# A change to a kernel

A Trainium2 kernel in raw Bass. Each change is traced through the code before it is run; then its result is given, and at the end why.

## The inputs

From the reference program:

~~~python
kernel_name = 'mk_macaron_d1_jaxref_r4_99d15d'
~~~

The reference program's inputs, by name, type and shape:

~~~text
L0_attn_x: float32 [8, 512, 256]
L0_attn_Wq: float32 [256, 256]
L0_attn_Wk: float32 [256, 256]
L0_attn_Wv: float32 [256, 512]
L0_attn_Wg: float32 [256, 512]
L0_attn_Wgk: float32 [256, 4]
L0_attn_bgk: float32 [4]
L0_attn_Wo: float32 [512, 256]
L0_attn_gnorm_w: float32 [128]
L0_ffn_router_w: float32 [256, 8]
L0_ffn_router_b: float32 [8]
L0_ffn_sw1: float32 [256, 512]
L0_ffn_sb1: float32 [512]
L0_ffn_sw2: float32 [512, 256]
L0_ffn_sb2: float32 [256]
L0_ffn_rw1: float32 [8, 256, 512]
L0_ffn_rb1: float32 [8, 512]
L0_ffn_rw2: float32 [8, 512, 256]
L0_ffn_rb2: float32 [8, 256]
~~~

## The kernel

This version passes the check below. Parts that the changes do not touch are left out, as marked.

~~~python
from contextlib import ExitStack
import numpy as np
import concourse.bass as bass
from concourse import mybir
P = 128
F32 = mybir.dt.float32
F32R = mybir.dt.float32r
BF16 = mybir.dt.bfloat16
U32 = mybir.dt.uint32
ALU = mybir.AluOpType
ACT = mybir.ActivationFunctionType
AX_X = mybir.AxisListType.X
T = 4096
D = 256
TILES = T // P
GT = 4
G = TILES // GT
GN = GT * P
# ... lines 19 to 21 left out
E = 8
# ... lines 23 to 46 left out
        self.cycle, self.at = cycle + at // CYCLE, at % CYCLE
        self.half = self.at == CYCLE - 1
        self.number = CYCLE * self.cycle + self.at
        self.tiles = GT // 2 if self.half else GT
# ... lines 51 to 54 left out
        self.cols = GT * FULL + GT // 2 * self.of_its_kind if self.half else GT * self.of_its_kind
# ... lines 56 to 58 left out
    for at in range(first, CYCLE):
        run(Job(0, at))
    with eng.Fori(1, HALVES - 1) as cycle:
        for at in range(CYCLE):
            run(Job(cycle, at))
    for at in range((HALVES - 1) * CYCLE, last):
# ... lines 65 to 70 left out
B = 8
NH, DK, DV = 4, 64, 128
WALL = 2 * NH * DK + 2 * NH * DV
GLN = 16.0
# ... lines 75 to 81 left out
def constants(nc, k, dram):
    with ExitStack() as ctx:
        small_in = ctx.enter_context(nc.semaphore("small_in"))
        zeroed = ctx.enter_context(nc.semaphore("zeroed"))
        built = ctx.enter_context(nc.semaphore("built"))
        turned = ctx.enter_context(nc.semaphore("turned"))
        b1_rows = ctx.enter_context(nc.sbuf_tensor("b1_rows", [NX * KH, P], F32))
        ps = ctx.enter_context(nc.psum_tensor("const_ps", [P, 512], F32))
        sb2 = ctx.enter_context(nc.sbuf_tensor("sb2_rows", [P, D], F32))
        all_ones = ctx.enter_context(nc.sbuf_tensor("all_ones", [P, E, E], F32))
        earlier = ctx.enter_context(nc.sbuf_tensor("earlier_f", [P, P], F32))
        router_split = ctx.enter_context(nc.semaphore("router_split"))
# ... lines 94 to 102 left out
        def _(act):
# ... lines 104 to 109 left out
            act.dma_start(sb2[:, :], dram["sb2"].rearrange("(o d) -> o d", o=1).to_broadcast([P, D])).then_inc(small_in, 16)
            act.wait_ge(small_in, 80)
        @block.gpsimd
        def _(pool):
            pool.memset(k.ident[:, :], 0.0).then_inc(zeroed, 1)
# ... lines 115 to 156 left out
        def _(pe):
            pe.wait_ge(built, 3)
            pe.wait_ge(small_in, 80)
            pe.transpose(ps[:, 0:NX * KH], b1_rows[:, :], k.ident[0:NX * KH, 0:NX * KH]).then_inc(turned, 1)
        @block.vector
        def _(dve):
# ... lines 163 to 173 left out
            dve.tensor_copy(k.b1[:, :, :], ps[:, 0:NX * KH].rearrange("p (x c) -> p x c", x=NX)).then_inc(built, 1)
            dve.tensor_scalar(k.half_sb2[:, :], sb2[:, :], 0.5, None, ALU.mult).then_inc(built, 1)
class Weights:
    def __init__(self, nc, ctx, name):
        def sb(n, shape, dt=F32):
            return ctx.enter_context(nc.sbuf_tensor(f"{name}_{n}", shape, dt))
        def sem(n):
            return nc.alloc_semaphore(f"{name}_{n}")
# ... lines 182 to 187 left out
    def w1_high(self, act, n):
        act.wait_ge(self.w1_loaded, 16 * n + 16)
        act.activation(self.w1_hi[:, :, :], self.w1_in[:, :, :], ACT.Copy).then_inc(self.w1_hi_done, 1)
    def w2_high(self, act, n):
        act.wait_ge(self.w2_loaded, 16 * n + 16)
        act.activation(self.w2_hi[:, :, :], self.w2_in[:, :, :], ACT.Copy).then_inc(self.w2_hi_done, 1)
    def w1_low(self, dve, n):
        dve.wait_ge(self.w1_hi_done, n + 1)
        dve.tensor_tensor(self.w1_lo[:, :, :], self.w1_in[:, :, :], self.w1_hi[:, :, :].bitcast(F32),
                          ALU.subtract).then_inc(self.w1_split, 1)
    def w2_low(self, dve, n):
        dve.wait_ge(self.w2_hi_done, n + 1)
        dve.tensor_tensor(self.w2_lo[:, :, :], self.w2_in[:, :, :], self.w2_hi[:, :, :].bitcast(F32),
                          ALU.subtract).then_inc(self.w2_split, 1)
def ffn(nc, k, dram, w, name, end):
    with ExitStack() as ctx:
        def sem(n):
            return nc.alloc_semaphore(f"{name}_{n}")
        def sb(n, shape, dt=F32):
            return ctx.enter_context(nc.sbuf_tensor(f"{name}_{n}", shape, dt))
        h32 = sb("h32", [P, KH, GN])
        h_hi = sb("h_hi", [P, KH, GN], F32R)
        with ExitStack() as early:
            early_bufs = [early.enter_context(nc.sbuf_tensor(f"{name}_early{n}", [P, width], F32))
# ... lines 212 to 238 left out
        TE = TILES * E
        logits, best, next_best, probs = (area(early_bufs[2], n * TE, TILES, E) for n in range(4))
        tie, rest = (area(early_bufs[3], n * TE, TILES, E) for n in range(2))
# ... lines 242 to 287 left out
        def bank(at, c, width=GN):
            return hid_ps[:, (KH * at + c) % HB, 0:width]
# ... lines 290 to 302 left out
        def _(pool):
            for n, part in enumerate(PARTS):
                wait_apart(pool, k, agg_done, n + 1)
                pool.tensor_scalar(var_eps[:, part, :], mean_var[:, part, :, 1], EPS, None, ALU.add).then_inc(eps_done, 1)
                pool.tensor_scalar(shift[:, part, :], mean_var[:, part, :, 0], -1.0, None, ALU.mult).then_inc(eps_done, 1)
                pool.wait_ge(eps_done, 2 * n + 1)
                half = k.neg_half[:, 0:GT].unsqueeze(1).to_broadcast([P, part.stop - part.start, GT])
                pool.tensor_tensor(rstd[:, part, :], var_eps[:, part, :], half, ALU.pow).then_inc(rstd_done, 1)
                pool.wait_ge(eps_done, 2 * n + 2)
                pool.wait_ge(rstd_done, n + 1)
                pool.tensor_tensor(shift[:, part, :], shift[:, part, :], rstd[:, part, :], ALU.mult).then_inc(shift_done, 1)
# ... lines 314 to 340 left out
        def _(sp):
# ... lines 342 to 357 left out
            def load_b2(j, e, reuse):
                if reuse:
                    sp.wait_ge(out_taken, GT * (SH + j.number - CYCLE + 1))
                sp.dma_start(b2_in[j.at][:, :], dram["rb2"][bass.ds(e, 1)].to_broadcast([P, D])).then_inc(b2_loaded[j.at], 16)
# ... lines 362 to 381 left out
        def _(act):
# ... lines 383 to 391 left out
            def x_high(g):
                act.wait_ge(x_turned, g + 1)
                act.activation(xT(0, g), turn_bufs(g)[:, :, :], ACT.Copy).then_inc(hi_done, 1)
# ... lines 395 to 400 left out
            def hidden(bias, i, at, reuse, width=GN):
                for c in range(KH):
# ... lines 403 to 405 left out
                    act.activation(h32[:, c, 0:width], bank(at, c, width), ACT.Gelu, bias=bias(c)).then_inc(gelu_done, 1)
            def high(i, reuse, width=GN):
                for c in range(KH):
# ... lines 409 to 413 left out
                    act.activation(h_hi[:, c, 0:width], h32[:, c, 0:width], ACT.Copy).then_inc(h_hi_done, 1)
# ... lines 415 to 432 left out
            def logits_copy(q):
                act.wait_ge(logits_routed, q + 1)
                act.activation(routed[q], routed_ps[q], ACT.Copy).then_inc(logits_copied, 1)
# ... lines 436 to 469 left out
        def _(dve):
# ... lines 471 to 482 left out
            def x_low(g):
                dve.wait_ge(hi_done, g + 1)
                dve.tensor_tensor(xT(1, g), turn_bufs(g)[:, :, :], xT(0, g).bitcast(F32), ALU.subtract).then_inc(lo_done, 1)
            def low(i, width=GN):
                for c in range(KH):
                    dve.wait_ge(h_hi_done, KH * i + c + 1)
                    dve.tensor_tensor(h_lo[:, c, 0:width], h32[:, c, 0:width], h_hi[:, c, 0:width].bitcast(F32),
                                      ALU.subtract).then_inc(h_split, 1)
            def job_low(j):
                dve.wait_ge(jobT_hi_done, j.number + 1)
                width = j.width
                dve.tensor_tensor(jobT_lo[:, :, 0:width], turn_ps[:, :, 0:width], jobT_hi[:, :, 0:width].bitcast(F32),
                                  ALU.subtract).then_inc(job_split, 1)
            def base(g):
                dve.wait_ge(out_taken, GT * g + GT)
                xg = k.x[:, bass.ds(GT * g, GT), :]
                dve.tensor_tensor(xg, xg, k.half_sb2[:, :].unsqueeze(1).to_broadcast([P, GT, D]), ALU.add).then_inc(based, 1)
# ... lines 500 to 507 left out
            def take(j, reuse):
# ... lines 509 to 512 left out
                for a in range(n // 2):
                    dve.wait_ge(out_done, GT * (SH + j.number) + share * (2 * a + 2))
                    dve.tensor_tensor(rows_out[:, 2 * a:2 * a + 2, :], out_ps[:, a, :].rearrange("p (t d) -> p t d", t=2),
                                      b2_in[j.at][:, :].unsqueeze(1).to_broadcast([P, 2, D]), ALU.add).then_inc(out_taken, 2 * share)
# ... lines 517 to 554 left out
            def highest(out, of, n):
                link(dve.tensor_reduce(top[:, n, :], of[:, :, :], AX_X, ALU.max))
                if n == 0:
                    dve.tensor_tensor(probs[:, :, :], of[:, :, :], by_token(top[:, n, :]), ALU.subtract).then_inc(exp_in, 1)
# ... lines 559 to 831 left out
class Combine:
# ... lines 833 to 876 left out
    def rows(self, dve):
        self.gated(dve, 0)
    def rest(self, dve):
        for g in range(1, G):
            self.gated(dve, g)
class AttentionStart:
    def __init__(self, nc, ctx, k, dram):
        def sb(n, shape, dt=F32):
            return ctx.enter_context(nc.sbuf_tensor(f"attn_{n}", shape, dt))
        def sem(n):
            return ctx.enter_context(nc.semaphore(f"attn_{n}"))
# ... lines 888 to 891 left out
        self.wo_in, self.wo_scaled = sb("wo_in", [P, NH, D]), sb("wo_scaled", [P, NH, D])
# ... lines 893 to 899 left out
        self.loaded, self.wo_scaled_done = sem("loaded"), sem("wo_scaled_done")
# ... lines 901 to 942 left out
    def weights(self, sp):
# ... lines 944 to 948 left out
        sp.dma_start(self.wo_in[:, :, :], dram["Wo"].rearrange("(h p) d -> p h d", p=P)).then_inc(self.loaded, 16)
        sp.dma_start(self.gnorm[:, :], dram["gnorm_w"].rearrange("(p o) -> p o", o=1)).then_inc(self.loaded, 16)
        sp.dma_start(self.wgk[:, :, :], dram["Wgk"].rearrange("(k p) h -> p k h", p=P)).then_inc(self.loaded, 16)
        sp.dma_start(self.bgk[:, :], dram["bgk"].rearrange("(o h) -> o h", o=1).to_broadcast([P, NH])).then_inc(self.loaded, 16)
# ... lines 953 to 955 left out
    def scalar(self, act):
        for n, part in enumerate((slice(0, 512), slice(512, WALL))):
            act.wait_ge(self.w_in_in[n], 32)
            act.activation(self.w_hi[:, :, part], self.w_in[:, :, part], ACT.Copy).then_inc(self.w_hi_done, 1)
    def gpsimd(self, pool):
        self.rsqrt(pool, 0)
    def split(self, dve):
        dve.wait_ge(self.loaded, 64)
        for h in range(NH):
            last = dve.tensor_scalar(self.wo_scaled[:, h, :], self.wo_in[:, h, :], self.gnorm[:, 0:1], 0.5, ALU.mult, ALU.mult)
        last.then_inc(self.wo_scaled_done, 1)
        for n, (part, done) in enumerate(((slice(0, 512), self.w_ready), (slice(512, WALL), self.vg_w_ready))):
            dve.wait_ge(self.w_hi_done, n + 1)
            dve.tensor_tensor(self.w_lo[:, :, part], self.w_in[:, :, part], self.w_hi[:, :, part].bitcast(F32), ALU.subtract
                              ).then_inc(done, 1)
    def rows(self, dve):
        dve.wait_ge(self.k.based, 1)
# ... lines 973 to 981 stand in the diff
            return ctx.enter_context(nc.semaphore(f"attn_{n}"))
        def sb(n, shape, dt=F32):
            return ctx.enter_context(nc.sbuf_tensor(f"attn_{n}", shape, dt))
        def bank(n):
# ... lines 986 to 992 stand in the diff
        xT_hi, xT_lo = sb("xT_hi", [P, KD, GN], F32R), sb("xT_lo", [P, KD, GN], F32R)
        z = sb("z", [P, GT, NH])
        z_min = sb("z_min", [P, GT, NH])
# ... lines 996 to 1009 stand in the diff
        k_fac = sb("k_fac", [P, NH])
        q_dec = sb("q_dec", [P, 2, 2, P])
        k_dec = sb("k_dec", [P, 2, NH, DK])
        v32 = sb("v32", [P, 2, NH * DV])
# ... lines 1014 to 1032 stand in the diff
        gk_done, z_done, z_abs_done, z_exp_done, z_log_done, z_min_done, log_sig_done, decay_done = (
            sem("gk_done"), sem("z_done"), sem("z_abs_done"), sem("z_exp_done"), sem("z_log_done"), sem("z_min_done"),
            sem("log_sig_done"), sem("decay_done"))
        qk_done, qk_copied = sem("qk_done"), sem("qk_copied")
        k_done, score_done, cum_done, v_done, g_done = (
            sem("k_done"), sem("score_done"), sem("cum_done"), sem("v_done"), sem("g_done"))
        cum_copied, cum_exp_done, col_copied, gap_done, gap_exp_done = (
            sem("cum_copied"), sem("cum_exp_done"), sem("col_copied"), sem("gap_done"), sem("gap_exp_done"))
        k_gap_done, k_fac_done, v_copied, tanh_done = sem("k_gap_done"), sem("k_fac_done"), sem("v_copied"), sem("tanh_done")
        q_dec_done, k_dec_done, masked, gated = sem("q_dec_done"), sem("k_dec_done"), sem("masked"), sem("gated")
        s_done, o_done, state_done = sem("s_done"), sem("o_done"), sem("state_done")
# ... lines 1044 to 1051 stand in the diff
        def schedule(eng, slot, drain):
            for c in range(GT):
                slot(0, c, 2)
            with eng.Fori(1, B - 2) as b:
                for c in range(GT):
                    slot(b, c, 2)
            for b in (B - 2, B - 1):
                for c in range(GT):
                    slot(b, c, B - 1 - b)
            drain()
        def before(b, c, back):
            if c >= back:
                return b, c - back
            if isinstance(b, int) and b == 0:
                return None
            return b - 1, c - back + GT
        @block.sync
        def _(sp):
            with sp.Fori(1, B) as b:
                begun.load_outputs(sp, b, True)
        @block.gpsimd
# ... lines 1073 to 1079 stand in the diff
            pool.affine_select(out=causal[:, :], in_=causal[:, :], compare_op=ALU.is_ge, fill=NEVER, base=0,
                               pattern=[[1, P]], channel_multiplier=-1).then_inc(const_ready, 1)
            pool.wait_ge(const_ready, 2)
            def out_rsqrt(b, c):
                n = GT * b + c
                wait_apart(pool, k, sum_done, n + 1)
                pool.tensor_scalar(o_mean[:, :], o_sum[:, :], 1.0 / DV, EPS, ALU.mult, ALU.add).then_inc(mean_done, 1)
                pool.wait_ge(mean_done, n + 1)
                pool.tensor_tensor(o_rstd[:, :], o_mean[:, :], k.neg_half[:, 0:NH], ALU.pow).then_inc(o_rstd_done, 1)
            def slot(b, c, more):
                if before(b, c, 2):
                    out_rsqrt(*before(b, c, 2))
                if c == 1 and more:
                    begun.rsqrt(pool, b + 1)
# ... lines 1094 to 1104 stand in the diff
            def scale(b):
                dve.wait_ge(turned, b)
                begun.scale(dve, b)
            def split(b):
                dve.wait_ge(copied, b + 1)
                if before(b, 0, 1):
# ... lines 1111 to 1113 left out
                dve.tensor_tensor(xT_lo[:, :, :], xT32[:, :, :], xT_hi[:, :, :].bitcast(F32), ALU.subtract).then_inc(split_done, 1)
            def logit(b):
                dve.wait_ge(gk_done, b + 1)
                dve.tensor_tensor(z[:, :, :], k_ps[:, GK:GK + GT * NH].rearrange("p (t h) -> p t h", h=NH),
                                  bgk[:, :].unsqueeze(1).to_broadcast([P, GT, NH]), ALU.add).then_inc(z_done, 1)
                dve.wait_ge(z_done, b + 1)
                dve.scalar_tensor_tensor(out=z_abs[:, :, :], in0=z[:, :, :], scalar=-1.0, in1=z[:, :, :],
                                         op0=ALU.mult, op1=ALU.min).then_inc(z_abs_done, 1)
                dve.tensor_scalar(z_min[:, :, :], z[:, :, :], 0.0, None, ALU.min).then_inc(z_min_done, 1)
            def log_sigmoid(b):
                dve.wait_ge(z_log_done, b + 1)
                dve.wait_ge(z_min_done, b + 1)
                if before(b, 0, 1):
# ... lines 1127 to 1150 stand in the diff
                n = GT * b + c
                dve.wait_ge(cum_exp_done, n + 1)
                if c == 0:
                    dve.wait_ge(qk_copied, 4 * (b + 1))
                if before(b, c, 2):
                    dve.wait_ge(o_done, n - 1)
                for i in range(2):
                    rows = slice(DK * i, DK * i + DK)
                    last = dve.tensor_tensor(q_dec[rows, c % 2, :, :], q_pad[rows, :, i, c * P:(c + 1) * P],
# ... lines 1160 to 1163 left out
                dve.tensor_tensor(k_dec[:, c % 2, :, :], k_ps[:, 0:NH * DK].rearrange("p (h d) -> p h d", h=NH),
                                  k_fac[:, :].unsqueeze(2).to_broadcast([P, NH, DK]), ALU.mult).then_inc(k_dec_done, 1)
# ... lines 1166 to 1171 left out
            def swish(b, c):
                n = GT * b + c
                dve.wait_ge(tanh_done, n + 1)
                if before(b, c, 2):
                    dve.wait_ge(o_gated_done, n - 1)
                dve.scalar_tensor_tensor(out=gate[:, c % 2, :], in0=tanh_g[:, :], scalar=1.0, in1=g_ps[:, :],
                                         op0=ALU.add, op1=ALU.mult).then_inc(gated, 1)
            def update(b, c):
                n = GT * b + c
                dve.wait_ge(o_done, n + 1)
# ... lines 1182 to 1196 stand in the diff
                dve.wait_ge(sq_done, n + 1)
                if before(b, c, 1):
                    dve.wait_ge(mean_done, n)
                dve.tensor_reduce(o_sum[:, :], o_sq[:, :, :], AX_X, ALU.add).then_inc(sum_done, 1)
            def swish_out(b, c):
                dve.tensor_tensor(o32[:, :], o32[:, :], gate[:, c % 2, :], ALU.mult).then_inc(o_swished, 1)
            def norm_out(b, c):
                n = GT * b + c
                dve.wait_ge(o_swished, n + 1)
                dve.wait_ge(o_rstd_done, n + 1)
                if before(b, c, 1):
# ... lines 1208 to 1217 stand in the diff
                xt = k.x[:, n, :]
                dve.tensor_tensor(xt, y_ps[:, 0:D], xt, ALU.add).then_inc(y_added, 1)
            def slot(b, c, more):
                mid, tail = before(b, c, 1), before(b, c, 2)
                if tail:
                    square_sum(*tail)
                    swish_out(*tail)
                if c and more > 1:
                    begun.add_outputs(dve, b + 2, (slice(0, 3), slice(3, 6), slice(6, 8))[c - 1])
# ... lines 1227 to 1230 left out
                if tail:
                    norm_out(*tail)
                if c == 0:
                    log_sigmoid(b)
                    if not before(b, 0, 1):
# ... lines 1236 to 1247 stand in the diff
                    update(*mid)
                if tail:
                    add_out(*tail)
                if c == 0 and more:
                    begun.aggregate(dve, b + 1)
                if c == 3 and more:
                    split(b + 1)
            def drain():
                before_last, last = (B - 1, GT - 2), (B - 1, GT - 1)
                square_sum(*before_last)
                swish_out(*before_last)
# ... lines 1259 to 1268 stand in the diff
            schedule(dve, slot, drain)
        @block.scalar
        def _(act):
            def copy(b):
                act.wait_ge(turned, b + 1)
                if before(b, 0, 1):
                    act.wait_ge(gk_done, b)
                    act.wait_ge(split_done, b)
                act.activation(xT32[:, 0, :], v_ps[:, :], ACT.Copy)
                act.activation(xT32[:, 1, :], g_ps[:, :], ACT.Copy).then_inc(copied, 1)
# ... lines 1279 to 1283 left out
            def qk_copy(b):
                if before(b, 0, 1):
                    act.wait_ge(score_done, GT * b)
# ... lines 1287 to 1299 stand in the diff
                if before(b, c, 2):
                    act.wait_ge(o_done, n - 1)
                act.activation(v32[:, c % 2, :], v_ps[:, :], ACT.Copy).then_inc(v_copied, 1)
                act.wait_ge(cum_done, n + 1)
                if before(b, c, 1):
                    act.wait_ge(gap_done, n)
                act.activation(cum[:, :, :], cum_ps[:, :].rearrange("p (h t) -> p h t", h=NH), ACT.Copy).then_inc(cum_copied, 1)
                act.wait_ge(cum_copied, n + 1)
                if before(b, c, 2):
                    act.wait_ge(state_done, states(*before(b, c, 2)))
                    act.wait_ge(q_dec_done, n - 1)
                act.activation(cum_exp[:, c % 2, :, :], cum[:, :, :], ACT.Exp).then_inc(cum_exp_done, 1)
                act.wait_ge(k_gap_done, n + 1)
                if before(b, c, 1):
# ... lines 1314 to 1320 stand in the diff
                act.activation(gap_exp[:, :, :], gap[:, :, :], ACT.Exp).then_inc(gap_exp_done, 1)
                act.wait_ge(g_done, n + 1)
                if before(b, c, 1):
                    act.wait_ge(gated, n)
                act.activation(tanh_g[:, :], g_ps[:, :], ACT.Tanh, scale=0.5).then_inc(tanh_done, 1)
            def out_copy(b, c):
                n = GT * b + c
                act.wait_ge(o_done, n + 1)
                if before(b, c, 1):
                    act.wait_ge(o_gated_done, n)
                    act.wait_ge(sum_done, n)
# ... lines 1332 to 1343 stand in the diff
                    out_copy(*tail)
                if c == 0:
                    copy(b)
# ... lines 1347 to 1359 stand in the diff
            def product(out, pairs):
                for i, (w, x) in enumerate(pairs):
                    last = pe.matmul(out, w, x, start=(i == 0), stop=(i == len(pairs) - 1))
                return last
            def turn(b):
                pe.wait_ge(xn_done, b + 1)
                if before(b, 0, 1):
# ... lines 1367 to 1372 left out
            def decay_logits(b):
                pe.wait_ge(copied, b + 1)
                if before(b, 0, 1):
                    pe.wait_ge(k_dec_done, GT * b)
                for t in range(GT):
                    last = product(k_ps[:, GK + NH * t:GK + NH * (t + 1)],
                                   [(xT32[:, kd, t * P:(t + 1) * P], wgk[:, kd, :]) for kd in range(KD)])
                last.then_inc(gk_done, 1)
            def qk(b):
                pe.wait_ge(split_done, b + 1)
# ... lines 1383 to 1389 stand in the diff
                toks = slice(c * P, (c + 1) * P)
                return product(out, [(x[:, kd, toks], w[:, kd, at:at + width]) for kd in range(KD)
                                     for x, w in ((xT_hi, w_hi), (xT_hi, w_lo), (xT_lo, w_hi))])
            def front(b, c):
                n = GT * b + c
# ... lines 1395 to 1419 stand in the diff
                for a in range(2):
                    last = product(score_ps[:, 256 * a:256 * a + 256],
                                   [(kT[:, a, c * P:(c + 1) * P], q_pad[:, a, :, c * P:(c + 1) * P])])
# ... lines 1423 to 1425 left out
                rows(g_ps[:, :], b, c, 1024, 512).then_inc(g_done, 1)
            def mid(b, c):
                n = GT * b + c
                pe.wait_ge(v_copied, n + 1)
                pe.wait_ge(k_dec_done, n + 1)
                pe.wait_ge(masked, n + 1)
                if before(b, c, 1):
                    pe.wait_ge(state_done, states(*before(b, c, 1)))
                    pe.wait_ge(o_copied, n)
                if c < GT - 1:
                    for a in range(2):
                        for i in range(2):
                            h = 2 * a + i
                            last = product(s_ps[DK * i:DK * i + DK, a * DV:(a + 1) * DV],
# ... lines 1440 to 1451 stand in the diff
            def turn_out(b, c):
                n = GT * b + c
                pe.wait_ge(o_gated_done, n + 1)
                if before(b, c, 1):
                    pe.wait_ge(y_added, n)
                for h in range(NH):
                    last = pe.transpose(y_ps[:, h * P:(h + 1) * P], o_gated[:, h * DV:(h + 1) * DV], k.ident[:, :])
# ... lines 1459 to 1468 stand in the diff
                    if m:
                        mid(*m)
                    decay_logits(b)
                    qk(b)
                    if m:
                        turn_out(*tail)
                    front(b, 0)
                    if m:
                        project(*tail)
# ... lines 1478 to 1482 left out
                if tail:
                    project(*tail)
                if c == 3 and more:
                    turn(b + 1)
            def drain():
                mid(B - 1, GT - 1)
                for c in (GT - 2, GT - 1):
                    turn_out(B - 1, c)
                    project(B - 1, c)
            turn(0)
# ... lines 1493 to 1499 stand in the diff
        k.xT_hi = early.enter_context(nc.sbuf_tensor(f"{name}_xT_hi", [P, KD, SH * GN], F32R))
        k.xT_lo = early.enter_context(nc.sbuf_tensor(f"{name}_xT_lo", [P, KD, SH * GN], F32R))
        if name == "ffn1":
            k.lane_is = early.enter_context(nc.sbuf_tensor(f"{name}_lane_is", [P, 2, CP, P], BF16))
def expert_layer(nc, k, dram, name, end):
    with nc.cleanup_on_exit():
        with ExitStack() as phase:
            if name == "ffn2":
                k.lane_is = phase.enter_context(nc.sbuf_tensor(f"{name}_lane_is", [P, 2, CP, P], BF16))
# ... lines 1509 to 1513 left out
def macaron(nc, dram):
    k = Core()
    with ExitStack() as ctx:
        def sb(n, shape, dt=F32):
            return ctx.enter_context(nc.sbuf_tensor(n, shape, dt))
        k.x = sb("x", [P, TILES, D])
        k.ident = sb("ident", [P, P])
# ... lines 1521 to 1533 left out
        k.earlier, k.ones_b = sb("earlier", [P, P], BF16), sb("ones_b", [P, P], BF16)
# ... lines 1535 to 1546 left out
        dram["xn_rows"] = nc.dram_tensor("xn_rows", (T, D), F32, kind="Internal").ap()
        dram["slot_y"] = nc.dram_tensor("slot_y", (TOP * T + SLOTS, D), F32, kind="Internal").ap()
        k.passed = ctx.enter_context(nc.semaphore("passed"))
        k.x_in = [ctx.enter_context(nc.semaphore(f"x_in{g}")) for g in range(4)]
        k.ffns = 0
        constants(nc, k, dram)
        with ExitStack() as begin:
            turned_rows(nc, begin, k, "ffn1")
            begun = AttentionStart(nc, begin, k, dram)
# ... lines 1556 to 1566 left out
def kernel(**inputs):
# ... lines 1568 to 1573 left out
    for name, short in _INS.items():
        a = _np.ascontiguousarray(inputs[name])
        arrays[f"in_{short}"] = a
        dram[short] = nc.dram_tensor(f"in_{short}", a.shape, _mybir.dt.from_np(a.dtype), kind="ExternalInput").ap()
    shape = inputs["L0_attn_x"].shape
    dram["out"] = nc.dram_tensor("out_x", shape, _mybir.dt.float32, kind="ExternalOutput").ap()
# ... lines 1580 to 1582 left out
~~~

## The check

Each version is built for the chip and then run in the instruction-level simulator with its race detector on. The run must end, and the outputs must be finite and agree with the reference within bounds. A version can fail by a data race, a semaphore race, a deadlock, NaN or inf, wrong values, a read of memory that it has not written, or a refusal by the build. The simulator fills memory that was never written with NaN and refuses most reads of bytes that still belong to an earlier tile. The race detector takes semaphore waits and drains, with what follows from them, as order. Queue order serves between TensorE's matmuls and transposes, except in the row-tile case below; on another engine it does not order a compute instruction's write after an earlier compute instruction's read, whatever the distance. It also counts as data races, when nothing orders them, two engines on one PSUM bank and 32-partition quadrant, reads included; two matmuls from different row tiles of one tiling mode into one bank and quadrant; and two Pool instructions in which different Q7 cores both read or both write the same 16 partitions, the cores being counted from each operand's start partition. A wait on an engine's compute instruction covers its earlier compute instructions. Most reads of SBUF or PSUM bytes last written under another tensor's name are refused, padding included.

## Change 1, to the kernel above

~~~diff
--- before.py
+++ after.py
@@ -973,9 +973,8 @@
         self.add_outputs(dve, 0, slice(0, 8))
         self.statistics(dve, 0)
         self.aggregate(dve, 0)
+    def rest(self, dve):
         self.scale(dve, 0)
-    def rest(self, dve):
-        pass
 def attention(nc, k, dram, begun):
     with ExitStack() as ctx:
         def sem(n):
@@ -986,7 +985,6 @@
             return ctx.enter_context(nc.psum_tensor(f"attn_{n}_ps", [P, 512], F32))
         w_hi, w_lo, xn = begun.w_hi, begun.w_lo, begun.xn
         wo_scaled, wgk, bgk = begun.wo_scaled, begun.wgk, begun.bgk
-        wo_hi, wo_lo = sb("wo_hi", [P, NH, D], F32R), sb("wo_lo", [P, NH, D], F32R)
         upto = sb("upto", [P, P])
         causal = sb("causal", [P, P])
         xT32 = sb("xT32", [P, KD, GN])
@@ -996,14 +994,15 @@
         z_abs = sb("z_abs", [P, GT, NH])
         z_exp = sb("z_exp", [P, GT, NH])
         z_log = sb("z_log", [P, GT, NH])
-        decay = sb("decay", [P, GT, NH])
+        BY_HEAD, LOW_AT = GT * NH, 32
+        decay = sb("decay", [P, P])
+        cum_rows = sb("cum_rows", [P, P], F32R)
+        select = sb("select", [P, BY_HEAD, P], F32R)
         kT = sb("kT", [P, 2, GN])
         q_pad = sb("q_pad", [P, 2, 2, GN])
-        decay_hi, decay_lo = sb("decay_hi", [P, GT, NH], F32R), sb("decay_lo", [P, GT, NH], F32R)
-        upto_hi = sb("upto_hi", [P, P], F32R)
         cum = sb("cum", [P, NH, P])
         cum_exp = sb("cum_exp", [P, 2, NH, P])
-        cum_col = sb("cum_col", [P, NH])
+        cum_col = sb("cum_col", [P, GT, NH])
         gap = sb("gap", [P, NH, P])
         gap_exp = sb("gap_exp", [P, NH, P])
         k_gap = sb("k_gap", [P, NH])
@@ -1014,19 +1013,19 @@
         score = sb("score", [P, 2, NH, P])
         tanh_g = sb("tanh_g", [P, NH * DV])
         gate = sb("gate", [P, 2, NH * DV])
-        state = sb("state", [P, 2, 2, DV])
+        state = sb("state", [P, 2, DV])
         o32 = sb("o32", [P, NH * DV])
         o_sq = sb("o_sq", [P, NH, DV])
         o_sum = sb("o_sum", [P, NH])
         o_mean = sb("o_mean", [P, NH])
         o_rstd = sb("o_rstd", [P, NH])
         o_gated = sb("o_gated", [P, NH * DV])
-        oT_hi, oT_lo = sb("oT_hi", [P, NH * P], F32R), sb("oT_lo", [P, NH * P], F32R)
+        oT = sb("oT", [P, NH * P])
         cum_ps, score_ps, v_ps, g_ps = bank("cum"), bank("score"), bank("v"), bank("g")
         o_ps, s_ps, y_ps, k_ps = bank("o"), bank("s"), bank("y"), bank("k")
-        COL, GK = NH * DK, NH * DK + 16
-        decay_made, decay_hi_done = sem("decay_made"), sem("decay_hi_done")
-        upto_done, wo_hi_done, wo_ready, loaded = sem("upto_done"), sem("wo_hi_done"), sem("wo_ready"), begun.loaded
+        COL, GK, ROWS = NH * DK, NH * DK + BY_HEAD, NH * DK + 2 * BY_HEAD
+        rows_summed, rows_hi_done, rows_split = sem("rows_summed"), sem("rows_hi_done"), sem("rows_split")
+        selected, loaded = sem("selected"), begun.loaded
         w_ready, vg_w_ready, xn_done = begun.w_ready, begun.vg_w_ready, begun.xn_done
         const_made, const_ready, wo_scaled_done = sem("const_made"), sem("const_ready"), begun.wo_scaled_done
         turned, copied, hi_done, split_done = sem("turned"), sem("copied"), sem("hi_done"), sem("split_done")
@@ -1044,8 +1043,7 @@
         o_copied, sq_done, sum_done, mean_done, o_rstd_done, o_gated_done = (
             sem("o_copied"), sem("sq_done"), sem("sum_done"), sem("mean_done"), sem("o_rstd_done"), sem("o_gated_done"))
         o_swished = sem("o_swished")
-        oT_done, oT_hi_done, oT_split, y_done, y_added = (
-            sem("oT_done"), sem("oT_hi_done"), sem("oT_split"), sem("y_done"), sem("y_added"))
+        oT_done, oT_copied, y_done, y_added = sem("oT_done"), sem("oT_copied"), sem("y_done"), sem("y_added")
         block = ctx.enter_context(nc.Block())
         def states(b, c):
             return (GT - 1) * b + min(c + 1, GT - 1)
@@ -1073,7 +1071,7 @@
         def _(pool):
             pool.memset(causal[:, :], 0.0).then_inc(const_made, 1)
             pool.memset(q_pad[:, :, :, :], 0.0).then_inc(const_made, 1)
-            pool.memset(state[:, :, :, :], 0.0).then_inc(const_made, 1)
+            pool.memset(decay[:, :], 0.0).then_inc(const_made, 1)
             pool.wait_ge(const_made, 3)
             pool.affine_select(out=upto[:, :], in_=k.ones[:, :], compare_op=ALU.is_ge, fill=0.0, base=0,
                                pattern=[[1, P]], channel_multiplier=-1).then_inc(const_ready, 1)
@@ -1094,11 +1092,9 @@
             def drain():
                 out_rsqrt(B - 1, GT - 2)
                 out_rsqrt(B - 1, GT - 1)
-            pool.tensor_copy(upto_hi[:, :], upto[:, :]).then_inc(upto_done, 1)
-            pool.wait_ge(wo_scaled_done, 1)
-            pool.tensor_copy(wo_hi[:, :, :], wo_scaled[:, :, :]).then_inc(wo_hi_done, 1)
-            pool.wait_ge(wo_hi_done, 1)
-            pool.tensor_tensor(wo_lo[:, :, :], wo_scaled[:, :, :], wo_hi[:, :, :].bitcast(F32), ALU.subtract).then_inc(wo_ready, 1)
+            pool.tensor_tensor(select[:, :, :], k.ident[:, 0:BY_HEAD].unsqueeze(2).to_broadcast([P, BY_HEAD, P]),
+                               k.ident[:, LOW_AT:LOW_AT + BY_HEAD].unsqueeze(2).to_broadcast([P, BY_HEAD, P]), ALU.add
+                               ).then_inc(selected, 1)
             schedule(pool, slot, drain)
         @block.vector
         def _(dve):
@@ -1127,24 +1123,30 @@
                     dve.wait_ge(cum_done, GT * b)
                 dve.tensor_tensor(z_min[:, :, :], z_min[:, :, :], z_log[:, :, :], ALU.subtract).then_inc(log_sig_done, 1)
                 dve.wait_ge(log_sig_done, b + 1)
-                dve.tensor_scalar(decay[:, :, :], z_min[:, :, :], 1.0 / GLN, None, ALU.mult).then_inc(decay_made, 1)
-                dve.wait_ge(decay_made, b + 1)
-                dve.tensor_copy(decay_hi[:, :, :], decay[:, :, :]).then_inc(decay_hi_done, 1)
-                dve.wait_ge(decay_hi_done, b + 1)
-                dve.tensor_tensor(decay_lo[:, :, :], decay[:, :, :], decay_hi[:, :, :].bitcast(F32), ALU.subtract
-                                  ).then_inc(decay_done, 1)
+                for at in (0, LOW_AT):
+                    last = dve.tensor_scalar(decay[:, at:at + BY_HEAD], z_min[:, :, :].rearrange("p t h -> p (t h)"), 1.0 / GLN,
+                                             None, ALU.mult)
+                last.then_inc(decay_done, 1)
+            def cum_split(b):
+                dve.wait_ge(rows_summed, b + 1)
+                summed = k_ps[:, ROWS:ROWS + P]
+                lows = slice(LOW_AT, LOW_AT + BY_HEAD)
+                dve.tensor_copy(cum_rows[:, :], summed).then_inc(rows_hi_done, 1)
+                dve.tensor_copy(cum_col[:, :, :], k_ps[:, COL:COL + BY_HEAD].rearrange("p (t h) -> p t h", h=NH)
+                                ).then_inc(col_copied, 1)
+                dve.wait_ge(rows_hi_done, b + 1)
+                dve.tensor_tensor(cum_rows[lows, :], summed[lows, :], cum_rows[lows, :].bitcast(F32), ALU.subtract
+                                  ).then_inc(rows_split, 1)
             def gaps(b, c):
                 n = GT * b + c
-                dve.wait_ge(cum_done, n + 1)
-                dve.tensor_copy(cum_col[:, :], k_ps[:, COL:COL + NH]).then_inc(col_copied, 1)
-                dve.wait_ge(col_copied, n + 1)
+                dve.wait_ge(col_copied, b + 1)
                 dve.wait_ge(cum_copied, n + 1)
                 if before(b, c, 1):
                     dve.wait_ge(k_fac_done, n)
                     dve.wait_ge(gap_exp_done, n)
-                dve.tensor_tensor(k_gap[:, :], cum[:, :, P - 1], cum_col[:, :], ALU.subtract).then_inc(k_gap_done, 1)
+                dve.tensor_tensor(k_gap[:, :], cum[:, :, P - 1], cum_col[:, c, :], ALU.subtract).then_inc(k_gap_done, 1)
                 for h in range(NH):
-                    last = dve.scalar_tensor_tensor(out=gap[:, h, :], in0=cum[:, h, :], scalar=cum_col[:, h:h + 1],
+                    last = dve.scalar_tensor_tensor(out=gap[:, h, :], in0=cum[:, h, :], scalar=cum_col[:, c, h:h + 1],
                                                     in1=causal[:, :], op0=ALU.subtract, op1=ALU.min)
                 last.then_inc(gap_done, 1)
             def decayed(b, c):
@@ -1182,15 +1184,15 @@
                 if before(b, c, 1):
                     dve.wait_ge(state_done, states(*before(b, c, 1)))
                 new = s_ps[:, 0:2 * DV].rearrange("p (a d) -> p a d", a=2)
-                for i in range(2):
-                    rows = slice(DK * i, DK * i + DK)
-                    if c == 0:
-                        last = dve.tensor_copy(state[rows, :, i, :], new[rows, :, :])
-                        continue
-                    for a in range(2):
-                        last = dve.scalar_tensor_tensor(out=state[rows, a, i, :], in0=state[rows, a, i, :],
-                                                        scalar=cum_exp[rows, c % 2, 2 * a + i, P - 1:P],
-                                                        in1=new[rows, a, :], op0=ALU.mult, op1=ALU.add)
+                if c == 0:
+                    last = dve.tensor_copy(state[:, :, :], new)
+                else:
+                    for i in range(2):
+                        rows = slice(DK * i, DK * i + DK)
+                        for a in range(2):
+                            last = dve.scalar_tensor_tensor(out=state[rows, a, :], in0=state[rows, a, :],
+                                                            scalar=cum_exp[rows, c % 2, 2 * a + i, P - 1:P],
+                                                            in1=new[rows, a, :], op0=ALU.mult, op1=ALU.add)
                 last.then_inc(state_done, 1)
             def square_sum(b, c):
                 n = GT * b + c
@@ -1208,10 +1210,6 @@
                     dve.wait_ge(oT_done, n)
                 dve.tensor_tensor(o_gated[:, :].rearrange("p (h d) -> p h d", h=NH), o32[:, :].rearrange("p (h d) -> p h d", h=NH),
                                   o_rstd[:, :].unsqueeze(2).to_broadcast([P, NH, DV]), ALU.mult).then_inc(o_gated_done, 1)
-            def out_low(b, c):
-                n = GT * b + c
-                dve.wait_ge(oT_hi_done, n + 1)
-                dve.tensor_tensor(oT_lo[:, :], y_ps[:, :], oT_hi[:, :].bitcast(F32), ALU.subtract).then_inc(oT_split, 1)
             def add_out(b, c):
                 n = GT * b + c
                 dve.wait_ge(y_done, n + 1)
@@ -1236,12 +1234,9 @@
                         begun.add_outputs(dve, 1, slice(0, 8))
                     if more:
                         begun.statistics(dve, b + 1)
-                    if tail:
-                        out_low(*tail)
+                    cum_split(b)
                 gaps(b, c)
                 decayed(b, c)
-                if tail and c:
-                    out_low(*tail)
                 mask(b, c)
                 swish(b, c)
                 if mid and c:
@@ -1259,10 +1254,8 @@
                 norm_out(*before_last)
                 square_sum(*last)
                 swish_out(*last)
-                out_low(*before_last)
                 norm_out(*last)
                 add_out(*before_last)
-                out_low(*last)
                 add_out(*last)
             split(0)
             dve.wait_ge(const_ready, 2)
@@ -1287,13 +1280,13 @@
                     act.wait_ge(q_dec_done, GT * b)
                 else:
                     act.wait_ge(const_ready, 2)
-                for a, ps in enumerate((cum_ps, score_ps)):
+                for a, ps in enumerate((v_ps, g_ps)):
                     act.wait_ge(qk_done, 4 * b + a + 1)
-                    act.activation(kT[:, a, :], ps[:, :], ACT.Copy).then_inc(qk_copied, 1)
-                for a, ps in enumerate((v_ps, g_ps)):
-                    act.wait_ge(qk_done, 4 * b + a + 3)
                     act.activation(q_pad[0:DK, a, 0, :], ps[0:DK, :], ACT.Copy, scale=DK ** -0.5)
                     act.activation(q_pad[DK:P, a, 1, :], ps[DK:P, :], ACT.Copy, scale=DK ** -0.5).then_inc(qk_copied, 1)
+                for a, ps in enumerate((cum_ps, score_ps)):
+                    act.wait_ge(qk_done, 4 * b + a + 3)
+                    act.activation(kT[:, a, :], ps[:, :], ACT.Copy).then_inc(qk_copied, 1)
             def front(b, c, tail):
                 n = GT * b + c
                 act.wait_ge(v_done, n + 1)
@@ -1314,7 +1307,7 @@
                     act.wait_ge(k_dec_done, n)
                 act.activation(k_fac[:, :], k_gap[:, :], ACT.Exp).then_inc(k_fac_done, 1)
                 if tail:
-                    out_high(*tail)
+                    out_turned_copy(*tail)
                 act.wait_ge(gap_done, n + 1)
                 if before(b, c, 1):
                     act.wait_ge(masked, n)
@@ -1332,12 +1325,12 @@
                 act.activation(o32[:, :], o_ps[:, :], ACT.Copy).then_inc(o_copied, 1)
                 act.wait_ge(o_copied, n + 1)
                 act.activation(o_sq[:, :, :].rearrange("p h d -> p (h d)"), o32[:, :], ACT.Square).then_inc(sq_done, 1)
-            def out_high(b, c):
+            def out_turned_copy(b, c):
                 n = GT * b + c
                 act.wait_ge(oT_done, n + 1)
                 if before(b, c, 1):
                     act.wait_ge(y_done, n)
-                act.activation(oT_hi[:, :], y_ps[:, :], ACT.Copy).then_inc(oT_hi_done, 1)
+                act.activation(oT[:, :], y_ps[:, :], ACT.Copy).then_inc(oT_copied, 1)
             def slot(b, c, more):
                 tail = before(b, c, 2)
                 if tail:
@@ -1347,13 +1340,13 @@
                     log1p_exp(b)
                     qk_copy(b)
                     if tail:
-                        out_high(*tail)
+                        out_turned_copy(*tail)
                 front(b, c, tail if c else None)
             def drain():
                 out_copy(B - 1, GT - 2)
                 out_copy(B - 1, GT - 1)
-                out_high(B - 1, GT - 2)
-                out_high(B - 1, GT - 1)
+                out_turned_copy(B - 1, GT - 2)
+                out_turned_copy(B - 1, GT - 1)
             schedule(act, slot, drain)
         @block.tensor
         def _(pe):
@@ -1383,7 +1376,7 @@
                 if before(b, 0, 1):
                     pe.wait_ge(cum_copied, GT * b)
                     pe.wait_ge(masked, GT * b)
-                for ps, at in ((cum_ps, 256), (score_ps, 384), (v_ps, 0), (g_ps, 128)):
+                for ps, at in ((v_ps, 0), (g_ps, 128), (cum_ps, 256), (score_ps, 384)):
                     product(ps[:, :], [(w[:, kd, at:at + P], x[:, kd, :]) for kd in range(KD)
                                        for w, x in ((w_hi, xT_hi), (w_hi, xT_lo), (w_lo, xT_hi))]).then_inc(qk_done, 1)
             def rows(out, b, c, at, width):
@@ -1395,25 +1388,30 @@
                 if c:
                     pe.wait_ge(v_copied, n)
                 else:
-                    pe.wait_ge(qk_copied, 4 * (b + 1))
+                    pe.wait_ge(qk_copied, 4 * b + 2)
+                if c == 0:
+                    if before(b, c, 1):
+                        pe.wait_ge(k_dec_done, n)
+                    pe.wait_ge(z_done, b + 1)
+                    pe.wait_ge(decay_done, b + 1)
+                    pe.matmul(k_ps[:, COL:COL + BY_HEAD], upto[:, :], decay[:, 0:BY_HEAD], start=True, stop=True)
+                    pe.matmul(k_ps[:, ROWS:ROWS + P], decay[:, :], upto[:, :], start=True, stop=True).then_inc(rows_summed, 1)
                 if not before(b, c, 1):
                     pe.wait_ge(vg_w_ready, 1)
                 rows(v_ps[:, :], b, c, 512, 512).then_inc(v_done, 1)
-                if before(b, c, 1):
+                if c:
                     pe.wait_ge(k_dec_done, n)
-                if c == 0:
-                    pe.wait_ge(z_done, b + 1)
+                else:
+                    pe.wait_ge(rows_split, b + 1)
+                    pe.wait_ge(col_copied, b + 1)
+                    pe.wait_ge(qk_copied, 4 * (b + 1))
                 for a in range(2):
                     last = pe.transpose(k_ps[:, a * P:(a + 1) * P], kT[:, a, c * P:(c + 1) * P], k.ident[:, :])
                 last.then_inc(k_done, 1)
-                if c == 0:
-                    pe.wait_ge(decay_done, b + 1)
-                product(k_ps[:, COL:COL + NH], [(upto[:, :], decay[:, c, :])])
                 if c:
                     pe.wait_ge(cum_copied, n)
                 for h in range(NH):
-                    last = product(cum_ps[:, h * P:(h + 1) * P],
-                                   [(part[:, c, h:h + 1].to_broadcast([P, P]), upto_hi[:, :]) for part in (decay_hi, decay_lo)])
+                    last = pe.matmul(cum_ps[:, h * P:(h + 1) * P], select[:, NH * c + h, :], cum_rows[:, :], start=True, stop=True)
                 last.then_inc(cum_done, 1)
                 if c:
                     pe.wait_ge(masked, n)
@@ -1440,12 +1438,13 @@
                                            [(k_dec[:, c % 2, h, :], v32[:, c % 2, h * DV:(h + 1) * DV])])
                     last.then_inc(s_done, 1)
                 for a in range(2):
-                    if c:
-                        pe.matmul(o_ps[:, 256 * a:256 * a + 256], q_dec[:, c % 2, a, :],
-                                  state[:, a, :, :].rearrange("p i d -> p (i d)"), start=True, stop=True,
-                                  skip_group_check=True)
-                    for h in (2 * a, 2 * a + 1):
+                    for i in range(2):
+                        h = 2 * a + i
                         cols = slice(h * DV, (h + 1) * DV)
+                        of_head = slice(DK * i, DK * i + DK)
+                        if c:
+                            pe.matmul(o_ps[:, cols], q_dec[of_head, c % 2, a, :], state[of_head, a, :], start=True, stop=True,
+                                      skip_group_check=True)
                         last = pe.matmul(o_ps[:, cols], score[:, c % 2, h, :], v32[:, c % 2, cols],
                                          start=(c == 0), stop=True, skip_group_check=True)
                 last.then_inc(o_done, 1)
@@ -1459,10 +1458,9 @@
                 last.then_inc(oT_done, 1)
             def project(b, c):
                 if not before(b, c, 1):
-                    pe.wait_ge(wo_ready, 1)
-                pe.wait_ge(oT_split, GT * b + c + 1)
-                product(y_ps[:, 0:D], [(o[:, h * P:(h + 1) * P], w[:, h, :]) for h in range(NH)
-                                       for o, w in ((oT_hi, wo_hi), (oT_hi, wo_lo), (oT_lo, wo_hi))]).then_inc(y_done, 1)
+                    pe.wait_ge(wo_scaled_done, 1)
+                pe.wait_ge(oT_copied, GT * b + c + 1)
+                product(y_ps[:, 0:D], [(oT[:, h * P:(h + 1) * P], wo_scaled[:, h, :]) for h in range(NH)]).then_inc(y_done, 1)
             def slot(b, c, more):
                 m, tail = before(b, c, 1), before(b, c, 2)
                 if c == 0:
@@ -1493,7 +1491,7 @@
             pe.wait_ge(w_ready, 1)
             pe.wait_ge(loaded, 64)
             pe.wait_ge(const_ready, 2)
-            pe.wait_ge(upto_done, 1)
+            pe.wait_ge(selected, 1)
             schedule(pe, slot, drain)
 def turned_rows(nc, ctx, k, name):
     with ExitStack() as early:
~~~

### Trace

1. Inventory, in diff order.
- `AttentionStart`: `self.scale(dve, 0)` moves from `rows` to `rest`.
- Tensors: `wo_hi/lo`, `decay_hi/lo` and `upto_hi` go. `decay` becomes [P,P]. `cum_rows` [P,P] F32R and `select` [P,16,P] F32R are new. `cum_col` is [P,4,4], `state` [P,2,DV], and one fp32 `oT` is kept.
- `k_ps` columns: COL 256, GK 272, ROWS 288. Semaphores `rows_summed`, `rows_hi_done`, `rows_split`, `selected` and `oT_copied` replace seven others.
- Pool: memsets `decay` instead of `state`, and builds `select`.
- DVE: `decay` is written twice, `cum_split` is new, `gaps` indexes `cum_col` by c, `update` copies `state` in one instruction at c=0, `out_low` goes.
- ACT: `qk_copy` takes v/g first, and `out_turned_copy` replaces `out_high`.
- PE: `qk` order, two batch sums in `front`, `select` matmuls, K=64 state matmuls in `mid`, fp32 `project`.

2. Space. Per partition, removed: wo_hi/lo 8192, decay_hi/lo 128, upto_hi 512, half of state 1024, one oT 2048, in all 11904 bytes. Added: decay 448, cum_rows 512, select 8192, cum_col 48, in all 9200. SBUF shrinks. ROWS ends at 288+128=416, below 512, so `k_ps` stays in one bank.

3. Does moving `scale` lose it? `rest` is a hook that `Combine` also has beside `rows`. Its call lies in left-out lines. The printed lines show only the same DVE work being deferred, with `xn_done` still waited for by `turn(0)`. Nothing printed contradicts that.

4. Is `decay` fully written? Pool memsets all [P,P], waits `const_made` 3, then raises `const_ready`. DVE waits `const_ready` 2 before its schedule, so its writes to columns 0:16 and 32:48 follow the memset. The other columns stay 0. The second write carries `decay_done`, which covers the first.
- `state` loses its memset. At c=0 `tensor_copy(state[:, :, :], new)` writes all of it, and `mid` reads state only `if c:` after `state_done`. No unwritten read.

5. Values. `decay.T @ upto` gives row j = sum over s≤t of decay[s,j], with j = 4t'+h from "p t h -> p (t h)". Rows 0–15 and 32–47 hold the same sums and the rest are zero. `tensor_copy` makes all of `cum_rows` the rounded high part, then rows 32–47 become `summed - high`. `select[:, j, :]` is 1 at partitions j and 32+j, so its matmul puts high+low of row 4c+h on every output partition. `cum_col[:, c, h]` comes from `upto.T @ decay`, the same sum per token. The indices agree for c=0, h=0 (j=0) and c=3, h=3 (j=15).

6. Operands of `cum_split`: one PSUM input and one SBUF input, both starting at partition 32. The in-place subtract has matching element addresses, and the high copy is complete through `rows_hi_done` b+1. `select` is SBUF only, on Pool, all operands starting at partition 0. PE waits `selected` 1. Both are legal.

7. Does `cum_split(b)` overwrite `cum_rows` or `cum_col` under a reader? PE's reads of `cum_rows` for b-1 end with `cum_done` 4b, which DVE waits for in `log_sigmoid(b)`. `cum_col` has DVE readers in `gaps(b-1,3)`, and queue order does not cover a write after them. The wait on `rows_summed` b+1 does. PE raises it after `pe.wait_ge(k_dec_done, n)`, n=4b, and that k_dec instruction follows the `gaps` instructions on DVE. Closed.
- `z_min`: `decay_made` is gone, so does `logit(b+1)` overwrite it under the scaling reads? `logit` waits `gk_done` b+2, raised by PE after front(b,0) waited `decay_done` b+1. Closed.
- `decay` of the next batch is written after `cum_done` 4b, which follows PE's reads.

8. `k_ps` bank. In front(b,0), PE waits `k_dec_done` 4b, `z_done` b+1 and `decay_done` b+1, then writes COL and ROWS. DVE reads both after `rows_summed`. PE returns to the bank (transposes) only after `rows_split` and `col_copied` b+1. For c≥1 it waits `k_dec_done` n. No overlap. The two start=True sums clear bits only, and neither accumulates further.

9. `qk` and `qk_copy`. Both sides now take v, g, cum, score, with `qk_done` 4b+1..4b+4. PE overwrites `v_ps` after `qk_copied` 4b+2, which covers v and g. `cum_ps`, `score_ps` and the reads of `kT` come after 4(b+1). `q_pad` writes at b=0 follow `const_ready` 2, and later ones follow `score_done` and `q_dec_done` 4b. DVE's `qk_copied` 4(b+1) still means all four. `qk(b)` writing v/g first is covered by `split_done` b+1, since that follows `copied`.

10. Can the slots stall? At c=0 DVE does `norm_out(tail)`, `log_sigmoid`, then waits `rows_summed`. PE does mid, decay_logits, qk, turn_out(tail) (its `o_gated_done` is already raised), then front. Front needs `qk_copied` 4b+2 from ACT, which needs only `qk_done`, and `decay_done`, raised by DVE before it waits. After v rows, PE waits `rows_split`, which DVE produces from `rows_summed`. ACT's `out_turned_copy(tail)` waits `oT_done`, raised by turn_out before front. No cycle.
- Drain: PE turn_out(30), project(30), turn_out(31) waits `y_added` 31. DVE's norm_out(31) needs `oT_done` 31, then add_out(30) gives `y_added` 31. ACT copies 30 then 31, with `y_done` 31 between. It ends.

11. Output path. `oT` is read by project after `oT_copied` n+1. ACT rewrites it after `y_done` n. ACT's read of `y_ps` ends before project writes the bank. `wo_scaled` is waited for by `wo_scaled_done` 1, whose increment sits on the last of the four head writes. Both operands are fp32.

12. State matmuls. `state[rows, a, :]` holds head 2a+i on partitions 64i..64i+63, from `s_ps` at the same partitions. `q_dec[rows, c%2, a]` comes from `q_pad[rows, a, i]`, the same head. Contracting K=64 on `of_head` gives the former padded result. The start=True state matmul sets the bits of its 128 columns, the score matmul with start=False adds there, and the next head's start clears bits only after this head is finished. At c=0 the score matmul has start=True.

13. Is there a row-tile race in `o_ps`? Head 0 uses rows 0–63 and head 1 rows 64–127, both writing all quadrants of one bank, and the check does not order different row tiles by queue. Between them always stands `pe.matmul(o_ps[:, cols], score[...], v32[...])`, K=128, in another tiling mode. Queue order puts head 0's state matmul before it and head 1's after it. The sequence is tile 0, full, tile 64, full, tile 0, so two differing row tiles never follow each other directly. The Trainium skill says matmuls start and complete in program order, but asks for synchronisation between row tiles. The full-array matmul supplies the chain if order is followed through it.

14. `update`: c=0 copies after `o_done` n+1, and the last reader of the old state was mid(b-1,3), earlier on PE. c=1,2 update disjoint (i,a) pieces in place after the previous `state_done`. Counts stay three per batch. Waiting for `o_done` n+1 also covers `s_done`, which precedes it.

15. Weighing. Values, bits, waits and space all close. The riskiest access is the pair of K=64 matmuls from different row tiles into `o_ps`, closed by the full-array score matmul between them. The unseen call of `rest` is a smaller doubt. The forecast is a pass, and the first fault otherwise would be a data race on that bank.

Verdict before the run: it passes the check (chance of passing: 77 in 100).

### Result

The version failed with a data race.

~~~text
PsumBankConflict: PSUM bank conflict (core 0): PE WRITE(attn_o_ps) and the earlier PE WRITE(attn_o_ps) both use PSUM bank 4, partitions 0-31, and nothing orders them: the earlier instruction is PE instruction #2541 and engine PE is only synchronized with PE instructions through #2512. PSUM collision: two Tensor Engine matmuls from different row tiles (stationary operands at SBUF partitions 0 and 64, tiling mode 64x128) write the same PSUM bank quadrant (partitions 0-127 and 0-127) without ordering. The PE array runs different row tiles of one tiling mode concurrently; on trn2 this is NRT error 1004 (PSUM_COLLISION) at 4 or more fp32 columns per matmul and silently wrong sums at 1-2 columns.
Prior Instruction I-6798 :  PE Matmult out=[dt.float32@attn_o_ps_set:[[512, 128], [1, 128]]] in=[dt.float32@attn_state_set:[[256, 64], [1, 128]], dt.float32@attn_q_dec_set+256:[[512, 64], [1, 128]]] start_tensor_calc=True stop_tensor_calc=True tile_size=(64, 128) tile_position=(0, 0) 
Current Instruction I-6800 :  PE Matmult out=[dt.float32@attn_o_ps_set+128:[[512, 128], [1, 128]]] in=[dt.float32@attn_state_set+16384:[[256, 64], [1, 128]], dt.float32@attn_q_dec_set+33024:[[512, 64], [1, 128]]] start_tensor_calc=True stop_tensor_calc=True tile_size=(64, 128) tile_position=(64, 0) 
~~~

## Trying a fix

Step 13 names the pair but clears it wrongly. The message sets I-6798, head 0's state matmul from SBUF partition 0, against I-6800, head 1's from partition 64; both are in tiling mode 64x128 and write all quadrants of `attn_o_ps`, bank 4. The score matmul between them only starts and ends in queue order; no wait covers it, and PE is synchronized with itself only through #2512, before the current instruction's predecessor #2541. The line that set it off contracts `q_dec[of_head, ...]` over 64 partitions. Heads 1 and 2, and 2 and 3, meet in the same way. A repair must make PE wait for the first row tile's completion. Taking heads 0 and 2 first, then 1 and 3, needs one wait per `mid`; a padded state would undo the change. Successive `mid` calls are already ordered through `o_copied`.

~~~diff
--- before.py
+++ after.py
@@ -1044,4 +1044,5 @@
             sem("o_copied"), sem("sq_done"), sem("sum_done"), sem("mean_done"), sem("o_rstd_done"), sem("o_gated_done"))
         o_swished = sem("o_swished")
+        o_tile_done = sem("o_tile_done")
         oT_done, oT_copied, y_done, y_added = sem("oT_done"), sem("oT_copied"), sem("y_done"), sem("y_added")
         block = ctx.enter_context(nc.Block())
@@ -1438,6 +1439,8 @@
                                            [(k_dec[:, c % 2, h, :], v32[:, c % 2, h * DV:(h + 1) * DV])])
                     last.then_inc(s_done, 1)
-                for a in range(2):
-                    for i in range(2):
+                for i in range(2):
+                    if i:
+                        pe.wait_ge(o_tile_done, n + 1)
+                    for a in range(2):
                         h = 2 * a + i
                         cols = slice(h * DV, (h + 1) * DV)
@@ -1448,4 +1451,6 @@
                         last = pe.matmul(o_ps[:, cols], score[:, c % 2, h, :], v32[:, c % 2, cols],
                                          start=(c == 0), stop=True, skip_group_check=True)
+                    if i == 0:
+                        last.then_inc(o_tile_done, 1)
                 last.then_inc(o_done, 1)
             def turn_out(b, c):
~~~

The wait for `o_tile_done` n+1 covers both partition-0 state matmuls before the first partition-64 one is issued. Each score matmul still directly follows its state matmul, so the bits stay right, and head 3 stays last for `o_done`. The count rises once per chunk, and each later increment follows the wait. The change freed two more semaphores than it added, so one fits. A fault hidden later, perhaps in left-out lines, remains the main risk; a pass is likely. Chance of passing: 85 in 100.

The patched version passed the check.

The run confirms that the `o_tile_done` wait removes the conflict and that nothing else stops this version; it was not run on a chip. The patch cures the fault: row tile 64 starts only after row tile 0's writes have completed. It gives up the old head order. The word "must" in the try is too strict as a rule: row tiles that write different banks or different quadrants need no wait. At c = 0, where `mid` has no state matmul, the wait is more order than needed.

## Why change 1 failed

The deciding rule is in the check's text: queue order serves between TensorE's matmuls and transposes, "except in the row-tile case below", so two matmuls from different row tiles of one tiling mode into one bank and quadrant need a wait or an explicit drain between them. Before the change the state matmul took all 128 partitions of the zero-padded `state`, so it formed no row tile. On the chip, the Trainium skill's PSUM page measures error 1004 or wrong sums for such row tiles; harm with a full-array matmul between them was not tried here on a chip.

The trace in hindsight. Step 13 found the right pair and the right bank, then dismissed the fault. It said "The full-array matmul supplies the chain if order is followed through it", and nothing had established that "if". The check's exception for row tiles has no clause for a third matmul in between.

The step also leaned on the Trainium skill's program-order statement, although it noted itself that different row tiles need synchronisation. The inputs were all printed: `of_head = slice(DK * i, DK * i + DK)`, one `o_ps` bank, and no wait inside the loops.

Step 15 repeated the closing of step 13. Step 10 says that `qk_copied` 4b+2 "needs only `qk_done`"; after the first batch `qk_copy` also waits for `score_done` and `q_dec_done` 4b, as step 9 has it. Both belong to the batch before, so this makes no cycle. The byte sums of step 2 and the bank count of `k_ps` hold on recount.

To carry over. When a matmul is cut from full contraction to partition slices that form different row tiles of one tiling mode, such as those starting at 0 and 64 here, look for two that write one PSUM bank and quadrant. Put a semaphore wait between them, or let them write different banks or quadrants. A full-height matmul in between is not counted as order by this check.
